# A change to a kernel

A Trainium2 kernel in raw Bass. Each change is traced through the code before it is run; then its result is given, and at the end why.

## The inputs

The reference program's inputs, by name, type and shape:

~~~text
x: float32 [32, 32, 512]
cond_128: float32 [32, 128]
fside_S_0: float32 [32]
L0_cond_weight: float32 [32, 8, 9]
L0_cond_c_weight: float32 [32, 128]
L0_ffn_gate_w: float32 [512, 8]
L0_ffn_up_w: float32 [512, 1024]
L0_ffn_down_w: float32 [1024, 512]
L0_ffn_fc1_w: float32 [512, 256]
L0_ffn_fc2_w: float32 [256, 512]
L0_ffn_expert_w: float32 [256, 256]
L0_ffn_ln_gamma: float32 [512]
L0_ffn_ln_beta: float32 [512]
L1_cond_W0: float32 [128, 128]
L1_cond_b0: float32 [128]
L1_cond_W1: float32 [128, 128]
L1_cond_b1: float32 [128]
L1_cond_W2: float32 [128, 8]
L1_cond_b2: float32 [8]
L1_cond_weight: float32 [8, 32, 32, 1]
L1_cond_bias_k: float32 [8, 32]
L1_ffn_W: float32 [512, 512]
L1_ffn_b: float32 [512]
L1_ffn_Wq: float32 [256, 512]
L1_ffn_Wk: float32 [256, 512]
L1_ffn_A: float32 [8, 16, 512]
L1_ffn_Bm: float32 [8, 512, 16]
~~~

## The kernel

This version passes the check below. Parts that the changes do not touch are left out, as marked.

~~~python
import math
from contextlib import ExitStack
import concourse.bass as bass
from concourse import mybir
F32 = mybir.dt.float32
F32R = mybir.dt.float32r
ALU = mybir.AluOpType
ACT = mybir.ActivationFunctionType
AX_X = mybir.AxisListType.X
P = 128
BANK = 512
def bass_adaln_ffn(
    nc: bass.Bass,
    x: bass.AP,
    cond_128: bass.AP,
    fside_S_0: bass.AP,
    L0_cond_weight: bass.AP,
    L0_cond_c_weight: bass.AP,
    L0_ffn_gate_w: bass.AP,
    L0_ffn_up_w: bass.AP,
    L0_ffn_down_w: bass.AP,
    L0_ffn_fc1_w: bass.AP,
# ... lines 23 to 41 left out
):
    N, C, L = x.shape
    CD = cond_128.shape[1]
    INT = L0_ffn_up_w.shape[1]
    LAT = L0_ffn_fc1_w.shape[1]
    NE = L0_ffn_gate_w.shape[1]
    KT = L0_cond_weight.shape[2]
    CG = L0_cond_weight.shape[1]
    KE, CHID = L1_cond_W2.shape[1], L1_cond_W0.shape[1]
    E, R, _ = L1_ffn_A.shape
    DK = L1_ffn_Wq.shape[0] // E
    EPS = 1e-5
    SPT = P // C
    TILES = N // SPT
    HALVES = 2
    TPH = TILES // HALVES
    NPH = N // HALVES
    TOKH = TPH * P
    PH = L // P
    IC = INT // P
    LC = LAT // P
    G = C // CG
    QW = E * DK
    HH = E * R // 2
    EH = E // 2
    QKW = QW + HH
    NWIN = 3
    XW = P + 2
    NR = 3
    SCALE = 1.0 / math.sqrt(DK)
    assert L == BANK and TOKH == BANK and PH == 4 and C == 32 and KT == 9 and 2 * QKW == 640
    xt_dram = x.rearrange("(t s) c l -> (s c) t l", s=SPT)
    out_dram = out.rearrange("(t s) c l -> (s c) t l", s=SPT)
    with ExitStack() as ctx:
        def sb(name, shape, dt=F32, scope=ctx):
            return scope.enter_context(nc.sbuf_tensor(name, shape, dt))
        def sem(name):
            return ctx.enter_context(nc.semaphore(name))
        PS = ctx.enter_context(nc.psum_tensor("PS", [P, 8, BANK], F32))
        D = [PS[:, b, :] for b in range(4)]
        U = [PS[:, 4, :], PS[:, 5, :]]
        M = [PS[:, 6, :], PS[:, 7, :]]
        QK = [(U[0], U[1]), (M[0], M[1])]
        ident = sb("ident", [P, P])
        ones_r = sb("ones_r", [P, P], F32R)
        ones = sb("ones", [P, P])
        X = sb("X", [P, TILES, L])
        XS = sb("XS", [P, NPH, XW])
        wconv = sb("wconv", [P, NWIN, P])
# ... lines 91 to 97 left out
        ex_lo = sb("ex_lo", [P, LC, L], F32R)
        gate = sb("gate", [P, PH, NE])
        gate_hl = sb("gate_hl", [P, PH, P], F32R)
        logit = sb("logit", [P, TPH, NE])
        gamma = sb("gamma", [P, L])
        rowb = sb("rowb", [P, L])
        B0 = sb("B0", [P, N * C])
        B1 = sb("B1", [P, N * C])
        BD = sb("BD", [P, TILES, P])
        H_hi = sb("H_hi", [P, PH, TOKH], F32R)
        H_lo = sb("H_lo", [P, PH, TOKH], F32R)
        tf = sb("tf", [P, 2, PH, P])
        sbc = sb("sbc", [P, TOKH])
        top = sb("top", [P, TPH, 8])
        ssum = sb("ssum", [P, TPH])
        ssum_hi = sb("ssum_hi", [P, TPH], F32R)
        ssum_lo = sb("ssum_lo", [P, TPH], F32R)
        st6 = sb("st6", [P, 2, 6])
        mv = sb("mv", [P, TPH, 2])
        ve = sb("ve", [P, TPH])
        nhalf = sb("nhalf", [P, 1])
        rstd = sb("rstd", [P, TPH])
        qk_raw = sb("qk_raw", [P, PH, 2, QW])
        qs = sb("qs", [P, QW])
        pr = sb("pr", [P, QW])
        hw = sb("hw", [P, P])
        hwT_hi = sb("hwT_hi", [P, 2, P], F32R)
        hwT_lo = sb("hwT_lo", [P, 2, P], F32R)
        sm = sb("sm", [P, 2, 4, E])
        with ExitStack() as early:
            def se(name, shape):
                return sb(name, shape, F32, early)
# ... lines 130 to 146 left out
            att = se("att", [N, 4, KE])
            attT = se("attT", [KE, N])
            bk = se("bk", [KE, C])
        relu = sb("relu", [P, TOKH])
        ring = sb("ring", [P, NR - 1, 2, TOKH], F32R)
        with ExitStack() as later:
            wk = sb("wk", [KE, C, C], F32, later)
            prod1 = sb("prod1", [KE, N, C], F32, later)
            prod0 = sb("prod0", [CD, N, C], F32, later)
            agg = prod0[0:C]
        ring_last = sb("ring_last", [P, 2, TOKH], F32R)
        R_hi = [ring[:, 0, 0], ring[:, 1, 0], ring_last[:, 0]]
        R_lo = [ring[:, 0, 1], ring[:, 1, 1], ring_last[:, 1]]
        lat_hi = sb("lat_hi", [P, LC, TOKH], F32R)
        lat_lo = sb("lat_lo", [P, LC, TOKH], F32R)
        diag_hi, diag_lo = lat_hi[:, 0], lat_hi[:, 1]
        with ExitStack() as raw:
            up_raw = sb("up_raw", [P, PH, INT], F32, raw)
            dn_raw = sb("dn_raw", [P, IC, L], F32, raw)
            fc_raw = sb("fc_raw", [P, PH, LAT], F32, raw)
            fc2 = sb("fc2", [P, LC, L], F32, raw)
        qkT_hi = sb("qkT_hi", [P, PH, 2, QKW], F32R)
        qkT_lo = sb("qkT_lo", [P, PH, 2, QKW], F32R)
        wT_hi = sb("wT_hi", [P, PH, L], F32R)
        wT_lo = sb("wT_lo", [P, PH, L], F32R)
        bT_hi = sb("bT_hi", [P, L], F32R)
        bT_lo = sb("bT_lo", [P, L], F32R)
        w_raw = XS[:].rearrange("p n w -> p (n w)")[:, 0:PH * L].rearrange("p (c l) -> p c l", c=PH)
        tflat = tf[:].rearrange("p a b c -> p (a b c)")
        a_raw = tflat[:, 0:L].rearrange("p (c q) -> p c q", c=PH)
        b_raw = tflat[:, L:2 * L]
        prod0_hi, prod0_lo = (t[:, 0:2, :].rearrange("p a b -> p (a b)") for t in (H_hi, H_lo))
        prod1_hi, prod1_lo = (dn_lo[0:KE, i:i + 2, :].rearrange("p a b -> p (a b)") for i in (4, 6))
        fc2_hi, fc2_lo = dn_lo[:, 4:6, :], dn_lo[:, 6:8, :]
        exT_hi, exT_lo = (t.rearrange("p (c m) -> p c m", c=LC) for t in (ex_lo[:, 0, :], ex_lo[:, 1, :]))
        ld_c = sem("ld_c")
        ld_fs = sem("ld_fs")
        ld_wc = sem("ld_wc")
        ld_x = [sem(f"ld_x{i}") for i in range(4)]
        ld_ex = sem("ld_ex")
        ld_fc2 = sem("ld_fc2")
        ld_up = [sem(f"ld_up{i}") for i in range(2)]
        ld_fc = sem("ld_fc")
        ld_gate = sem("ld_gate")
        ld_dn = [sem(f"ld_dn{i}") for i in range(2)]
# ... lines 192 to 196 left out
        ld_ab = sem("ld_ab")
# ... lines 198 to 245 left out
        xs_v = sem("xs_v")
        xs_a = sem("xs_a")
        s_conv = sem("s_conv")
        s_tf = sem("s_tf")
        s_Hh = sem("s_Hh")
        s_H = sem("s_H")
        s_gatez = sem("s_gatez")
        s_gateh = sem("s_gateh")
        s_gate = sem("s_gate")
        s_logit = sem("s_logit")
        s_gT = sem("s_gT")
        s_gTs = sem("s_gTs")
        s_gp = sem("s_gp")
        s_top = sem("s_top")
        s_sum = sem("s_sum")
        s_sumh = sem("s_sumh")
        s_suml = sem("s_suml")
        s_diag = sem("s_diag")
        s_diagl = sem("s_diagl")
        s_sbp = sem("s_sbp")
        s_sb = sem("s_sb")
        s_latp = sem("s_latp")
        s_lats = sem("s_lats")
        s_lath = sem("s_lath")
        s_lat = sem("s_lat")
        s_upp = sem("s_upp")
        s_relu = sem("s_relu")
        s_sq = sem("s_sq")
        s_Rh = sem("s_Rh")
        s_R = sem("s_R")
        s_down = sem("s_down")
        s_ffn = sem("s_ffn")
        s_bn = sem("s_bn")
        s_mv = sem("s_mv")
        s_ve = sem("s_ve")
# ... lines 281 to 306 left out
        NG = 2 * PH + 2
        def wg_src(g):
            if g < PH:
                return qk_raw[:, g]
            if g < 2 * PH:
                return w_raw[:, g - PH]
            return a_raw.rearrange("p c (a q) -> p c a q", a=2) if g == 2 * PH else b_raw
        def wg_dst(g, hi):
            if g < PH:
                return (qkT_hi if hi else qkT_lo)[:, g, :, 0:QW]
            if g < 2 * PH:
                return (wT_hi if hi else wT_lo)[:, g - PH]
            if g == 2 * PH:
                return (qkT_hi if hi else qkT_lo)[:, :, :, QW:QKW]
            return (bT_hi if hi else bT_lo)[:]
        def wg_turned(g):
            flat = fc_raw[:].rearrange("p a b -> p (a b)") if g < G0 else qk_raw[:].rearrange("p c a q -> p (c a q)")
            n = (fc_raw.shape[1] * fc_raw.shape[2] if g < G0 else PH * L) // L
            v = flat[:, g % n * L:(g % n + 1) * L]
            if g < PH:
                return v.rearrange("p (a q) -> p a q", a=2)
            return v.rearrange("p (c a q) -> p c a q", c=PH, a=2) if g == 2 * PH else v
        def groups_after(h, c):
            if h == 0:
                return [c - PH] if c >= PH else []
            return {4: [G0], 5: [G0 + 1, G0 + 2], 6: [G0 + 3, G0 + 4], 7: [G0 + 5]}.get(c, [])
        def conv_bank(T):
            return ((U[0], U[1], D[2], D[3]), (U[0], U[1], M[0], M[1]))[T // TPH][T % TPH]
        def mix_bank(T):
            return (M[T] if T < 2 else D[T % TPH]).rearrange("p (c t) -> p c t", c=PH)
        def last_half(i):
            return (D[(TILES - 1) % TPH], D[0])[i][:, i * L // 2:(i + 1) * L // 2]
        def bcast_mid(ap, n):
            return ap.unsqueeze(1).broadcast_to([ap.shape[0], n, *ap.shape[1:]])
        def down_done(eng, i):
            h, c = divmod(i, IC)
            if c == IC - 1:
                eng.wait_ge(s_ffn, TPH * (h + 1))
            else:
                eng.wait_ge(s_down, h * (IC - 1) + c + 1)
        XPARTS = [(0, 1), (1, 2), (2, TPH), (TPH, TILES)]
        def phase_copies(eng, t0, t1):
            for s in range(SPT):
                for j in range(PH):
                    if (PH * s + j < 10) == (eng is nc.vector):
                        last = phase_copy(eng, s, j, t0, t1)
            return last
        def phase_copy(eng, s, j, t0, t1):
            src = X[C * s:C * (s + 1), t0:t1, :].rearrange("p t (m j) -> p t m j", j=PH)[:, :, :, j]
            a, b = t0 % TPH, (t1 - 1) % TPH + 1
            dst = XS[C * j:C * (j + 1), a * SPT:b * SPT, 1:1 + P]\
                .rearrange("p (t s) m -> p t s m", s=SPT)[:, :, s]
            if eng is nc.vector:
                return nc.vector.tensor_copy(dst, src)
            return nc.scalar.activation(dst, src, ACT.Copy)
        @block.sync
        def _(sp):
            def load_x(i):
                t0, t1 = XPARTS[i]
                sp.dma_start(X[:, t0:t1, :], xt_dram[:, t0:t1, :]).then_inc(ld_x[i], 16)
            load_x(0)
            sp.dma_start(c_nat[:], cond_128).then_inc(ld_c, 16)
            load_x(1)
            load_x(2)
            sp.dma_start(fsb[:], fside_S_0.partition_broadcast(P)).then_inc(ld_fs, 16)
            sp.dma_start(exraw[:], L0_ffn_expert_w.rearrange("(c p) m -> p c m", p=P)).then_inc(ld_ex, 16)
            for dst, src in ((W0, L1_cond_W0), (W1, L1_cond_W1), (W2, L1_cond_W2), (bk, L1_cond_bias_k)):
                sp.dma_start(dst[:], src).then_inc(ld_cond, 16)
            for dst, src in ((b0, L1_cond_b0), (b1, L1_cond_b1)):
                sp.dma_start(dst[:], src.rearrange("(p a) -> p a", a=1)).then_inc(ld_cond, 16)
            sp.dma_start(b2[:], L1_cond_b2.partition_broadcast(N)).then_inc(ld_cond, 16)
            sp.dma_start(wk[:], L1_cond_weight.rearrange("k o i a -> k o (i a)")).then_inc(ld_cond, 16)
            sp.dma_start(fc2[:], L0_ffn_fc2_w.rearrange("(c p) l -> p c l", p=P)).then_inc(ld_fc2, 16)
            sp.dma_start(gate[:], L0_ffn_gate_w.rearrange("(m p) e -> m p e", p=PH)).then_inc(ld_gate, 16)
            upv = L0_ffn_up_w.rearrange("(m p) i -> m p i", p=PH)
            sp.dma_start(up_raw[:, :, 0:INT // 2], upv[:, :, 0:INT // 2]).then_inc(ld_up[0], 16)
            sp.dma_start(fc_raw[:], L0_ffn_fc1_w.rearrange("(m p) i -> m p i", p=PH)).then_inc(ld_fc, 16)
            sp.dma_start(up_raw[:, :, INT // 2:INT], upv[:, :, INT // 2:INT]).then_inc(ld_up[1], 16)
            dnv = L0_ffn_down_w.rearrange("(c p) l -> p c l", p=P)
            for i in range(2):
                cs = slice(i * IC // 2, (i + 1) * IC // 2)
                sp.dma_start(dn_raw[:, cs, :], dnv[:, cs, :]).then_inc(ld_dn[i], 16)
            load_x(3)
            sp.dma_start(gamma[:], L0_ffn_ln_gamma.partition_broadcast(P)).then_inc(ld_gb, 16)
            sp.dma_start(rowb[:], L0_ffn_ln_beta.partition_broadcast(P)).then_inc(ld_gb, 16)
            def load_blocks(dst, w, sem_):
                wv = w.rearrange("(j c) (p a r) -> a p c j r", c=C, p=PH, r=C)
                for a in range(PH):
                    for p in range(PH):
                        sp.dma_start(dst[C * a:C * (a + 1), p].rearrange("c (j r) -> c j r", r=C), wv[a, p])\
                            .then_inc(sem_, 16)
            for i, w in enumerate((L1_ffn_Wq, L1_ffn_Wk)):
                load_blocks(qk_raw[:, :, i], w, ld_qk)
            sp.wait_ge(s_conv, TILES)
            load_blocks(w_raw, L1_ffn_W, ld_w)
            sp.wait_ge(s_H, TILES)
            load_blocks(a_raw, L1_ffn_A.rearrange("e r l -> (e r) l"), ld_ab)
            epb = C // R
            for a in range(PH):
                for e in range(epb):
                    bv = L1_ffn_Bm[a * epb + e].rearrange("(j c) r -> c j r", c=C)
                    sp.dma_start(b_raw[C * a:C * (a + 1)].rearrange("c (j e r) -> c j e r", e=epb, r=R)[:, :, e], bv)\
                        .then_inc(ld_ab, 16)
            sp.wait_ge(s_xb, TILES)
            sp.dma_start(rowb[:], L1_ffn_b.partition_broadcast(P)).then_inc(ld_b, 16)
            for T in range(TILES):
                sp.wait_ge(s_fin, T + 1)
                ls = slice(0, L if T < TILES - 1 else L // 2)
                sp.dma_start(out_dram[:, T, ls], X[:, T, ls]).then_inc(s_out, 16)
            sp.wait_ge(s_out, 16 * (TILES + 1))
        @block.gpsimd
        def _(pool):
            nc.gpsimd.memset(ident[:], 0.0).then_inc(s_ident, 1)
            nc.gpsimd.memset(wc_pad[:], 0.0).then_inc(s_zero, 1)
            pool.wait_ge(s_ident, 1)
# ... lines 422 to 433 left out
            nc.gpsimd.tensor_tensor(prod0[:], bcast_mid(cwT[:], N), cT[:].unsqueeze(2).broadcast_to([CD, N, C]),
                                    ALU.mult).then_inc(s_prod0, 1)
            nc.gpsimd.memset(nhalf[:], -0.5)
            nc.gpsimd.memset(gate_hl[:].bitcast(mybir.dt.uint32), 0).then_inc(s_gatez, 1)
            nc.gpsimd.memset(BD[:], 0.0).then_inc(s_zero, 1)
            pool.wait_ge(s_fc2h, 1)
            nc.gpsimd.tensor_tensor(fc2_lo, fc2[:], fc2_hi.bitcast(F32), ALU.subtract).then_inc(s_fc2, 1)
            pool.wait_ge(s_fch, 1)
            nc.gpsimd.tensor_tensor(fc_lo[:], fc_raw[:], fc_hi[:].bitcast(F32), ALU.subtract).then_inc(s_fc, 1)
            def split_dn(c):
                pool.wait_ge(s_dnh, c + 1)
                nc.gpsimd.tensor_tensor(dn_lo[:, c, :], dn_raw[:, c, :], dn_hi[:, c, :].bitcast(F32),
                                        ALU.subtract).then_inc(s_dn, 1)
            split_dn(0)
            pool.wait_ge(s_zero, 3)
# ... lines 449 to 456 left out
            def add_beta(T):
                if T == 0:
                    pool.wait_ge(ld_gb, 32)
                if T % TPH == 0:
                    pool.wait_ge(xs_v, 3 + T // TPH)
                    pool.wait_ge(xs_a, 3 + T // TPH)
                nc.gpsimd.tensor_tensor(X[:, T, :], X[:, T, :], rowb[:], ALU.add).then_inc(s_xb, 1)
            def norm_scale(T):
                t = T % TPH
                pool.wait_ge(s_mv, T + 1)
                if T >= TPH:
                    pool.wait_ge(s_x1, T - TPH + 1)
                nc.gpsimd.tensor_scalar(ve[:, t:t + 1], mv[:, t, 1:2], EPS, 1.0, ALU.add, ALU.mult)\
                    .then_inc(s_ve, 1)
                pool.wait_ge(s_ve, T + 1)
                nc.gpsimd.tensor_tensor(rstd[:, t:t + 1], ve[:, t:t + 1], nhalf[:], ALU.pow).then_inc(s_rstd, 1)
            def add_bias(h):
                for t in range(TPH):
                    T = h * TPH + t
                    pool.wait_ge(s_yp, T + 1)
                    nc.gpsimd.tensor_tensor(X[:, T, :], X[:, T, :], rowb[:], ALU.add).then_inc(s_x1b, 1)
            def group_split(g):
                pool.wait_ge(s_wgh, g + 1)
                nc.gpsimd.tensor_tensor(wg_dst(g, False), wg_turned(g), wg_dst(g, True).bitcast(F32), ALU.subtract)\
                    .then_inc(s_wg, 1)
# ... lines 482 to 499 left out
        def _(act):
            act.dma_start(wc_nat[:], L0_cond_weight).then_inc(ld_wc, 16)
            act.dma_start(cw_nat[:], L0_cond_c_weight).then_inc(ld_c, 16)
            act.wait_ge(s_ones, 1)
            nc.scalar.activation(ones_r[:], ones[:], ACT.Copy).then_inc(s_ones, 1)
            def shift_copies(i):
                act.wait_ge(ld_x[i], 16)
                phase_copies(nc.scalar, *XPARTS[i]).then_inc(xs_a, 1)
            def split_up(c):
                act.wait_ge(ld_up[c // (IC // 2)], 16)
                nc.scalar.activation(up_hi[:, c], up_raw[:, :, c * P:(c + 1) * P], ACT.Copy).then_inc(s_uph, 1)
            def split_dn(c):
                act.wait_ge(ld_dn[c // (IC // 2)], 16)
                nc.scalar.activation(dn_hi[:, c, :], dn_raw[:, c, :], ACT.Copy).then_inc(s_dnh, 1)
            def split_H(T):
                t = T % TPH
                act.wait_ge(s_tf, T + 1)
                nc.scalar.activation(H_hi[:, :, t * P:(t + 1) * P], tf[:, T % 2], ACT.Copy).then_inc(s_Hh, 1)
            def up_relu(i):
                act.wait_ge(s_upp, i + 1)
                if i:
                    act.wait_ge(s_sq, i)
                nc.scalar.activation(relu[:], U[i % 2], ACT.Relu).then_inc(s_relu, 1)
            def up_split(i):
                act.wait_ge(s_sq, i + 1)
                if i >= NR:
                    down_done(act, i - NR)
                nc.scalar.activation(R_hi[i % NR], U[i % 2], ACT.Copy).then_inc(s_Rh, 1)
            def scale_rows(h):
                act.wait_ge(s_sbp, h + 1)
                nc.scalar.activation(sbc[:], M[0], ACT.Copy).then_inc(s_sb, 1)
            def diag_low(h):
                act.wait_ge(s_suml, h + 1)
                for t in range(TPH):
                    last = nc.scalar.activation(diag_lo[:, t * P:(t + 1) * P], ident[:], ACT.Copy,
                                                scale=ssum_lo[:, t:t + 1].bitcast(F32))
                last.then_inc(s_diagl, 1)
            def gate_copy(h):
                act.wait_ge(s_gT, h + 1)
                if h:
                    act.wait_ge(s_lats, LC)
                nc.scalar.activation(sbc[0:2 * NE, :], M[0][0:2 * NE, :], ACT.Copy).then_inc(s_gTs, 1)
            def lat_split(n):
                act.wait_ge(s_lats, n + 1)
                if n == 0:
                    act.wait_ge(s_BD, SPT)
                nc.scalar.activation(lat_hi[:, n % LC], M[(n + 1) % LC], ACT.Copy).then_inc(s_lath, 1)
            def group_split(g):
                act.wait_ge(s_wgt, g + 1)
                nc.scalar.activation(wg_dst(g, True), wg_turned(g), ACT.Copy).then_inc(s_wgh, 1)
            for i in range(3):
                shift_copies(i)
            act.wait_ge(s_prod0, 1)
            nc.scalar.activation(prod0_hi, prod0[:].rearrange("d n o -> d (n o)"), ACT.Copy).then_inc(s_prod0h, 1)
            act.wait_ge(s_exTp, 1)
            nc.scalar.activation(exT_hi.rearrange("p c m -> p (c m)"), M[1], ACT.Copy).then_inc(s_exTh, 1)
            act.wait_ge(ld_fc2, 16)
            nc.scalar.activation(fc2_hi, fc2[:], ACT.Copy).then_inc(s_fc2h, 1)
            act.wait_ge(ld_cond, 16 * 8)
            act.wait_ge(s_c1p, 1)
# ... lines 560 to 570 left out
            for i in range(LC):
                act.wait_ge(s_E2p, i + 1)
                nc.scalar.activation(ex_hi[:, i, :], D[i], ACT.Copy).then_inc(s_E2h, 1)
            act.wait_ge(s_aTp, 1)
            nc.scalar.activation(attT[:], M[0][0:KE, 0:N], ACT.Copy).then_inc(s_aT, 1)
            act.wait_ge(ld_gate, 16)
            act.wait_ge(s_gatez, 1)
            nc.scalar.activation(gate_hl[:, :, 0:NE], gate[:], ACT.Copy).then_inc(s_gateh, 1)
            act.wait_ge(ld_fc, 16)
            nc.scalar.activation(fc_hi[:], fc_raw[:], ACT.Copy).then_inc(s_fch, 1)
            split_up(2)
            split_up(3)
            split_up(4)
            act.wait_ge(s_prod1, 1)
            nc.scalar.activation(prod1_hi, prod1[:].rearrange("k n o -> k (n o)"), ACT.Copy).then_inc(s_prod1h, 1)
            def make_B1():
                for i in range(2):
                    act.wait_ge(s_B1p, i + 1)
                    nc.scalar.activation(B1[:, i * BANK:(i + 1) * BANK], D[2 + i], ACT.Copy).then_inc(s_B1, 1)
            for h in range(HALVES):
                i0 = h * IC
                if h:
                    for t in range(TPH):
                        split_H(TPH + t)
                up_relu(i0)
                if h == 0:
                    gate_copy(h)
                    up_split(i0)
                else:
                    up_split(i0)
                    gate_copy(h)
                up_relu(i0 + 1)
                if h == 0:
                    split_dn(0)
                diag_low(h)
                if h == 0:
                    make_B1()
                scale_rows(h)
                up_split(i0 + 1)
                if h == 0:
                    split_up(5)
                up_relu(i0 + 2)
                up_split(i0 + 2)
                for n in range(LC):
                    if h == 0:
                        split_dn(1 + n)
                        split_up(6 + n)
                    lat_split(h * LC + n)
                for c in range(3, IC):
                    if h == 0:
                        split_dn(c)
                    up_relu(i0 + c)
                    up_split(i0 + c)
                    if h == 0 and c == 3:
                        act.wait_ge(s_conv, TPH)
# ... lines 626 to 628 left out
            def y_split(T):
                t = T % TPH
                act.wait_ge(s_yb, T + 1)
                nc.scalar.activation(H_hi[:, :, t * P:(t + 1) * P],
                                     mix_bank(T), ACT.Copy).then_inc(s_Yh, 1)
            def q_copy(T):
                act.wait_ge(s_qkp, T + 1)
                if T:
                    act.wait_ge(s_pr, T)
                nc.scalar.activation(qs[:], QK[T % 2][0][:, 0:QW], ACT.Copy).then_inc(s_q, 1)
            def exp_scores(T):
                act.wait_ge(s_nmx, T + 1)
                nc.scalar.activation(sm[:, T % 2, 2, :], sm[:, T % 2, 0, :], ACT.Exp, scale=SCALE,
                                     bias=sm[:, T % 2, 1, 1:2], accum_out=sm[:, T % 2, 3, 0:1]).then_inc(s_e, 1)
            def hw_split(T):
                act.wait_ge(s_hwp, T + 1)
                if T >= 2:
                    act.wait_ge(s_res, T - 1)
                nc.scalar.activation(hwT_hi[:, T % 2], QK[T % 2][0][:, 0:P], ACT.Copy).then_inc(s_hwh, 1)
            y_split(0)
            y_split(1)
# ... lines 650 to 668 left out
            hw_split(d)
            act.wait_ge(s_fin, TILES + 1)
            act.dma_start(out_dram[:, d, L // 2:L], X[:, d, L // 2:L]).then_inc(s_out, 16)
        @block.vector
        def _(dve):
            def shift_copies(i):
                dve.wait_ge(ld_x[i], 16)
                phase_copies(nc.vector, *XPARTS[i]).then_inc(xs_v, 1)
            def split_up(c):
                dve.wait_ge(s_uph, c + 1)
                nc.vector.tensor_tensor(up_lo[:, c], up_raw[:, :, c * P:(c + 1) * P], up_hi[:, c].bitcast(F32),
                                        ALU.subtract).then_inc(s_up, 1)
            def add_ctx(T):
                dve.wait_ge(s_conv, T + 1)
                if T == 0:
                    dve.wait_ge(s_B0, 2)
                if T >= 2:
                    dve.wait_ge(s_H, T - 1)
                nc.vector.tensor_tensor(
                    tf[:, T % 2].rearrange("m p (n o) -> m n p o", o=C),
                    conv_bank(T).rearrange("m (n p o) -> m n p o", n=SPT, p=PH),
                    B0[:, T * P:(T + 1) * P].rearrange("m (n o) -> m n o", o=C).unsqueeze(2)
                    .broadcast_to([P, SPT, PH, C]), ALU.add).then_inc(s_tf, 1)
            def split_H(T):
                t = T % TPH
                dve.wait_ge(s_Hh, T + 1)
                hs = slice(t * P, (t + 1) * P)
                nc.vector.tensor_tensor(H_lo[:, :, hs], tf[:, T % 2], H_hi[:, :, hs].bitcast(F32),
                                        ALU.subtract).then_inc(s_H, 1)
            def gate_sum(h):
                dve.wait_ge(s_gp, h + 1)
                parts = M[1][:, 0:TPH * 2 * NE].rearrange("p (t v e) -> p t e v", t=TPH, v=2)
                nc.vector.reduce_sum(logit[:], parts, AX_X).then_inc(s_logit, 1)
                dve.wait_ge(s_logit, h + 1)
                for t in range(TPH):
                    last = nc.vector.max(top[:, t], logit[:, t])
                last.then_inc(s_top, 1)
                dve.wait_ge(s_top, h + 1)
                nc.vector.tensor_tensor(ssum[:].unsqueeze(2), top[:, :, 0:1], top[:, :, 1:2], ALU.add)\
                    .then_inc(s_sum, 1)
                dve.wait_ge(s_sum, h + 1)
                nc.vector.tensor_copy(ssum_hi[:], ssum[:]).then_inc(s_sumh, 1)
                dve.wait_ge(s_sumh, h + 1)
                nc.vector.tensor_tensor(ssum_lo[:], ssum[:], ssum_hi[:].bitcast(F32), ALU.subtract).then_inc(s_suml, 1)
                for t in range(TPH):
                    last = nc.vector.tensor_scalar(diag_hi[:, t * P:(t + 1) * P], ident[:],
                                                   ssum_hi[:, t:t + 1].bitcast(F32), None, ALU.mult)
                last.then_inc(s_diag, 1)
            def up_square(i):
                dve.wait_ge(s_relu, i + 1)
                nc.vector.tensor_tensor(U[i % 2], U[i % 2], relu[:], ALU.mult).then_inc(s_sq, 1)
            def up_split(i):
                dve.wait_ge(s_Rh, i + 1)
                nc.vector.tensor_tensor(R_lo[i % NR], U[i % 2], R_hi[i % NR].bitcast(F32),
                                        ALU.subtract).then_inc(s_R, 1)
            def lat_scale(n):
                dve.wait_ge(s_latp, n + 1)
                dve.wait_ge(s_sb, n // LC + 1)
                b = M[(n + 1) % LC]
                nc.vector.tensor_tensor(b, b, sbc[:], ALU.mult).then_inc(s_lats, 1)
            def lat_split(n):
                dve.wait_ge(s_lath, n + 1)
                nc.vector.tensor_tensor(lat_lo[:, n % LC], M[(n + 1) % LC], lat_hi[:, n % LC].bitcast(F32),
                                        ALU.subtract).then_inc(s_lat, 1)
            def turn_group(g):
                if g == 0:
                    dve.wait_ge(ld_qk, 16 * 2 * PH * PH)
                    dve.wait_ge(s_fc, 1)
                    dve.wait_ge(s_dn, IC // 2)
                elif g == G0:
                    dve.wait_ge(ld_w, 16 * PH * PH)
                    dve.wait_ge(s_dn, IC)
                elif g == 2 * PH:
                    dve.wait_ge(ld_ab, 16 * (PH * PH + E))
                if 2 <= g < G0:
# ... lines 744 to 747 left out
            def norm_stats(T):
                dve.wait_ge(s_ffn, T + 1)
                nc.vector.bn_stats(st6[:, T % 2], D[T % TPH]).then_inc(s_bn, 1)
                dve.wait_ge(s_bn, T + 1)
                if T >= TPH:
                    dve.wait_ge(s_ve, T - TPH + 1)
                nc.vector.bn_aggr(mv[:, T % TPH], st6[:, T % 2]).then_inc(s_mv, 1)
                dve.wait_ge(s_mv, T + 1)
                if T == 0:
                    dve.wait_ge(ld_gb, 32)
                nc.vector.scalar_tensor_tensor(D[T % TPH], D[T % TPH], mv[:, T % TPH, 0:1], gamma[:],
                                               ALU.subtract, ALU.mult).then_inc(s_cen, 1)
            def norm_apply(T):
                dve.wait_ge(s_rstd, T + 1)
                dve.wait_ge(s_cen, T + 1)
                dve.wait_ge(s_xb, T + 1)
                nc.vector.scalar_tensor_tensor(X[:, T, :], D[T % TPH], rstd[:, T % TPH:T % TPH + 1], X[:, T, :],
                                               ALU.mult, ALU.add).then_inc(s_x1, 1)
            nc.vector.memset(ones[:], 1.0).then_inc(s_ones, 1)
            dve.wait_ge(ld_wc, 16)
            dve.wait_ge(s_zero, 1)
            dve.wait_ge(s_gmask, 3)
            nc.vector.tensor_tensor(
                wc_pad[:, PH - 1:PH - 1 + KT, :].rearrange("p k (g i) -> p k g i", g=G),
                wc_nat[:].rearrange("p i k -> p k i").unsqueeze(2).broadcast_to([C, KT, G, CG]),
                gmask[:].unsqueeze(1).unsqueeze(3).broadcast_to([C, KT, G, CG]), ALU.mult).then_inc(s_wcp, 1)
            shift_copies(0)
            dve.wait_ge(s_wcT, 1)
# ... lines 776 to 782 left out
            nc.vector.tensor_tensor(prod0_lo, prod0[:].rearrange("d n o -> d (n o)"), prod0_hi.bitcast(F32),
                                    ALU.subtract).then_inc(s_prod0s, 1)
            dve.wait_ge(s_exTh, 1)
            nc.vector.tensor_tensor(exT_lo.rearrange("p c m -> p (c m)"), M[1],
                                    exT_hi.rearrange("p c m -> p (c m)").bitcast(F32), ALU.subtract).then_inc(s_exT, 1)
            dve.wait_ge(ld_fs, 16)
            for i in range(2):
# ... lines 790 to 804 left out
            dve.wait_ge(s_att, 2)
            nc.vector.tensor_scalar(att[:, 1, :], att[:, 0, :], att[:, 3, 1:2], None, ALU.subtract).then_inc(s_att, 1)
            add_ctx(3)
            split_H(2)
            dve.wait_ge(s_aexp, 1)
            nc.vector.reciprocal(att[:, 3, 2:3], att[:, 3, 0:1]).then_inc(s_att, 1)
            dve.wait_ge(s_att, 4)
            nc.vector.tensor_scalar(att[:, 0, :], att[:, 2, :], att[:, 3, 2:3], None, ALU.mult).then_inc(s_att, 1)
            split_H(3)
            dve.wait_ge(s_E2p, LC)
            for i in range(LC):
                dve.wait_ge(s_E2h, i + 1)
                nc.vector.tensor_tensor(ex_lo[:, i, :], D[i], ex_hi[:, i, :].bitcast(F32),
                                        ALU.subtract).then_inc(s_E2, 1)
            dve.wait_ge(s_gateh, 1)
            nc.vector.tensor_tensor(gate_hl[:, :, NE:2 * NE], gate[:], gate_hl[:, :, 0:NE].bitcast(F32),
                                    ALU.subtract).then_inc(s_gate, 1)
            dve.wait_ge(s_aT, 1)
            nc.vector.tensor_tensor(prod1[:], bcast_mid(bk[:], N), attT[:].unsqueeze(2).broadcast_to([KE, N, C]),
                                    ALU.mult).then_inc(s_prod1, 1)
            split_up(2)
            split_up(3)
            split_up(4)
            def split_prod1():
                dve.wait_ge(s_prod1h, 1)
                nc.vector.tensor_tensor(prod1_lo, prod1[:].rearrange("k n o -> k (n o)"), prod1_hi.bitcast(F32),
                                        ALU.subtract).then_inc(s_prod1s, 1)
            def turn_agg():
                dve.wait_ge(s_AGp, 1)
                for b in range(2):
                    nc.vector.transpose(agg[:, b * (C // 2):(b + 1) * (C // 2), :].rearrange("i o n -> i (o n)"),
                                        D[b][0:C, :]).then_inc(s_agg, 1)
# ... lines 837 to 877 left out
            def y_bias(T):
                dve.wait_ge(s_yp, T + 1)
                b = mix_bank(T)
                nc.vector.tensor_tensor(b, b, bcast_mid(B1[:, T * P:(T + 1) * P], PH), ALU.add).then_inc(s_yb, 1)
            def y_split(T):
                hs = slice(T % TPH * P, (T % TPH + 1) * P)
                dve.wait_ge(s_Yh, T + 1)
                nc.vector.tensor_tensor(H_lo[:, :, hs], mix_bank(T), H_hi[:, :, hs].bitcast(F32),
                                        ALU.subtract).then_inc(s_Y, 1)
            def scores(T):
                s = sm[:, T % 2]
                dve.wait_ge(s_q, T + 1)
                nc.vector.tensor_tensor(pr[:], QK[T % 2][1][:, 0:QW], qs[:], ALU.mult).then_inc(s_pr, 1)
                dve.wait_ge(s_pr, T + 1)
                nc.vector.reduce_sum(s[:, 0, :], pr[:].rearrange("p (e d) -> p e d", e=E), AX_X).then_inc(s_sc, 1)
                dve.wait_ge(s_sc, T + 1)
                nc.vector.reduce_max(s[:, 1, 0:1], s[:, 0, :], AX_X).then_inc(s_mx, 1)
                dve.wait_ge(s_mx, T + 1)
                nc.vector.tensor_scalar(s[:, 1, 1:2], s[:, 1, 0:1], -SCALE, None, ALU.mult).then_inc(s_nmx, 1)
            def weigh(T):
                s = sm[:, T % 2]
# ... lines 899 to 909 left out
            def hw_split(T):
                dve.wait_ge(s_hwh, T + 1)
                nc.vector.tensor_tensor(hwT_lo[:, T % 2], QK[T % 2][0][:, 0:P], hwT_hi[:, T % 2].bitcast(F32),
                                        ALU.subtract).then_inc(s_hwT, 1)
            def finish(T):
                dve.wait_ge(s_res, T + 1)
                dve.wait_ge(s_x1b, T + 1)
                nc.vector.tensor_tensor(X[:, T, :], D[T % TPH], X[:, T, :], ALU.add).then_inc(s_fin, 1)
            def finish_halves(T):
                dve.wait_ge(s_x1b, T + 1)
                for i in range(2):
                    dve.wait_ge(s_res, T + 1 + i)
                    ls = slice(i * L // 2, (i + 1) * L // 2)
                    nc.vector.tensor_tensor(X[:, T, ls], last_half(i), X[:, T, ls], ALU.add).then_inc(s_fin, 1)
# ... lines 924 to 966 left out
        def _(pe):
            def mm3(o, lh, ll, rh, rl, start, stop):
                nc.tensor.matmul(o, lh, rh, start=start, stop=False)
                nc.tensor.matmul(o, lh, rl, start=False, stop=False)
                return nc.tensor.matmul(o, ll, rh, start=False, stop=stop)
            def conv(T):
                if T == TPH:
                    pe.wait_ge(s_R, IC)
                if T == TPH + 2:
                    pe.wait_ge(s_lat, LC)
                for s in range(SPT):
                    for a in range(NWIN):
                        last = nc.tensor.matmul(conv_bank(T)[:, s * P:(s + 1) * P],
                                                XS[:, T % TPH * SPT + s, a:a + P], wconv[:, a],
                                                start=(a == 0), stop=(a == NWIN - 1))
                last.then_inc(s_conv, 1)
            def gate_rows(h):
                if h == 0:
                    pe.wait_ge(s_gate, 1)
                    pe.wait_ge(s_aT, 1)
                else:
                    pe.wait_ge(s_tf, TPH + 3)
                for p in range(PH):
                    nc.tensor.matmul(M[0], gate_hl[:, p], H_hi[:, p], start=(p == 0), stop=False)
                    last = nc.tensor.matmul(M[0], gate_hl[:, p], H_lo[:, p], start=False, stop=(p == PH - 1))
                last.then_inc(s_gT, 1)
            def gate_logits(h):
                pe.wait_ge(s_gTs, h + 1)
                if h == 0:
                    pe.wait_ge(s_exT, 1)
                else:
                    pe.wait_ge(s_tf, TILES)
                for t in range(TPH):
                    last = nc.tensor.transpose(M[1][:, t * 2 * NE:(t + 1) * 2 * NE],
                                               sbc[0:2 * NE, t * P:(t + 1) * P], ident[0:2 * NE, 0:2 * NE])
                last.then_inc(s_gp, 1)
            def up(i, part=None):
                h, c = divmod(i, IC)
                if h == 0:
                    pe.wait_ge(s_up, c + 1)
                if part is None:
                    part = slice(0, TOKH)
                if c < 2:
                    pe.wait_ge(s_H, TPH * h + part.stop // P)
                    pe.wait_ge(s_tf, TPH * h + c + 1)
                if i >= 2:
                    pe.wait_ge(s_R, i - 1)
                for p in range(PH):
                    last = mm3(U[i % 2][:, part], up_hi[:, c, p], up_lo[:, c, p], H_hi[:, p, part],
                               H_lo[:, p, part], p == 0, p == PH - 1)
                if part.stop == TOKH:
                    last.then_inc(s_upp, 1)
            def scale_rows(h):
                pe.wait_ge(s_diag, h + 1)
                pe.wait_ge(s_diagl, h + 1)
                nc.tensor.matmul(M[0], ones_r[:], diag_hi, start=True, stop=False)
                nc.tensor.matmul(M[0], ones_r[:], diag_lo, start=False, stop=True).then_inc(s_sbp, 1)
            def latent(n):
                h, c = divmod(n, LC)
                if c == 0:
                    pe.wait_ge(s_top, h + 1)
                else:
                    pe.wait_ge(s_sb, h + 1)
                if h == 0:
                    pe.wait_ge(s_fc, 1)
                for p in range(PH):
                    last = mm3(M[(n + 1) % LC], fc_hi[:, p, c * P:(c + 1) * P], fc_lo[:, p, c * P:(c + 1) * P],
                               H_hi[:, p], H_lo[:, p], p == 0, p == PH - 1)
                last.then_inc(s_latp, 1)
            def down(i):
                h, c = divmod(i, IC)
                pe.wait_ge(s_R, i + 1)
                if h == 0:
                    pe.wait_ge(s_dn, c + 1)
                for t in range(TPH):
                    if h and c == 0:
                        pe.wait_ge(s_x1, t + 1)
                    if h == 0 and c == 0:
# ... lines 1045 to 1054 left out
            def routed(h):
                pe.wait_ge(s_lat, LC * (h + 1))
                for t in range(TPH):
                    ts = slice(t * P, (t + 1) * P)
                    for c in range(LC):
                        mm3(D[t], lat_hi[:, c, ts], lat_lo[:, c, ts], ex_hi[:, c], ex_lo[:, c], False, False)
            def mix(T):
# ... lines 1062 to 1064 left out
                if T < 2:
                    pe.wait_ge(s_lat, HALVES * LC)
                elif T < TPH:
                    pe.wait_ge(s_x1, TPH + T + 1)
# ... lines 1069 to 1074 left out
            def qk(T):
                ts = slice(T % TPH * P, (T % TPH + 1) * P)
                pe.wait_ge(s_Y, T + 1)
                if T == 0:
                    pe.wait_ge(s_wg, NG)
                if T >= 2:
                    pe.wait_ge(s_hwT, T - 1)
                for a in range(2):
                    for p in range(PH):
                        last = mm3(QK[T % 2][a][:, 0:QKW], H_hi[:, p, ts], H_lo[:, p, ts],
                                   qkT_hi[:, p, a], qkT_lo[:, p, a], p == 0, p == PH - 1)
                last.then_inc(s_qkp, 1)
            def dense(T):
                ts = slice(T % TPH * P, (T % TPH + 1) * P)
                if T < 2:
                    pe.wait_ge(s_x1, TPH + T + 1)
                for p in range(PH):
                    mm3(D[T % TPH], H_hi[:, p, ts], H_lo[:, p, ts], wT_hi[:, p], wT_lo[:, p], p == 0, False)
            def turn_hw(T):
                pe.wait_ge(s_hw, T + 1)
                nc.tensor.transpose(QK[T % 2][0][:, 0:P], hw[:], ident[:]).then_inc(s_hwp, 1)
            def combine(T):
                pe.wait_ge(s_hwT, T + 1)
                mm3(D[T % TPH], hwT_hi[:, T % 2], hwT_lo[:, T % 2], bT_hi[:], bT_lo[:], False, True)\
                    .then_inc(s_res, 1)
            def dense_half(T, i):
                ts = slice(T % TPH * P, (T % TPH + 1) * P)
                ls = slice(i * L // 2, (i + 1) * L // 2)
                if i:
                    pe.wait_ge(s_fin, TILES - TPH + 1)
                for p in range(PH):
                    mm3(last_half(i), H_hi[:, p, ts], H_lo[:, p, ts], wT_hi[:, p, ls], wT_lo[:, p, ls], p == 0, False)
            def combine_half(T, i):
                ls = slice(i * L // 2, (i + 1) * L // 2)
                pe.wait_ge(s_hwT, T + 1)
                mm3(last_half(i), hwT_hi[:, T % 2], hwT_lo[:, T % 2], bT_hi[:, ls], bT_lo[:, ls], False, True)\
                    .then_inc(s_res, 1)
            def turn_expert():
                pe.wait_ge(ld_ex, 16)
                for mc in range(LC):
                    for lc in range(LC):
                        last = nc.tensor.transpose(M[1][:, mc * LAT + lc * P:mc * LAT + (lc + 1) * P],
                                                   exraw[:, lc, mc * P:(mc + 1) * P], ident[:])
                last.then_inc(s_exTp, 1)
# ... lines 1119 to 1128 left out
            nc.tensor.transpose(M[0][:, 0:N], c_nat[:], ident[0:N, 0:N])
            nc.tensor.transpose(M[0][:, N:N + C], cw_nat[:], ident[0:C, 0:C]).then_inc(s_cTp, 1)
            pe.wait_ge(s_wconv, 1)
            pe.wait_ge(s_zero, 2)
# ... lines 1133 to 1139 left out
            for i in range(2):
                bs = slice(i * BANK, (i + 1) * BANK)
                nc.tensor.matmul(D[i], ones_r[:], prod0_hi[:, bs], start=True, stop=False)
                nc.tensor.matmul(D[i], ones_r[:], prod0_lo[:, bs], start=False, stop=True).then_inc(s_B0p, 1)
            pe.wait_ge(ld_cond, 16 * 8)
            pe.wait_ge(s_cT, 1)
            nc.tensor.matmul(M[0][:, 0:N], W0[:], cT[:], start=True, stop=True).then_inc(s_c1p, 1)
            pe.wait_ge(xs_v, 3)
            pe.wait_ge(xs_a, 3)
            conv(2)
            conv(3)
            pe.wait_ge(s_c1, 1)
            nc.tensor.matmul(M[0][:, 0:N], W1[:], h1[:], start=True, stop=True).then_inc(s_c2p, 1)
            pe.wait_ge(s_exT, 1)
            pe.wait_ge(s_fc2, 1)
            pe.wait_ge(s_B0, 2)
            for lc in range(LC):
# ... lines 1157 to 1161 left out
                if lc == 0:
                    pe.wait_ge(s_c2, 1)
                    nc.tensor.matmul(M[0][0:N, 0:KE], h2[:], W2[:], start=True, stop=True).then_inc(s_lgp, 1)
            def turn_att():
                pe.wait_ge(s_att, 5)
                nc.tensor.transpose(M[0][0:KE, 0:N], att[:, 0, :], ident[0:N, 0:N]).then_inc(s_aTp, 1)
            def mixing():
                pe.wait_ge(s_aT, 1)
                pe.wait_ge(s_E2, LC)
                wf = wk[:].rearrange("k o i -> k (o i)")
                for b in range(2):
                    last = nc.tensor.matmul(D[b][0:N, :], attT[:], wf[:, b * BANK:(b + 1) * BANK],
                                            start=True, stop=True)
                last.then_inc(s_AGp, 1)
            def mixing_bias():
                pe.wait_ge(s_prod1s, 1)
                pe.wait_ge(s_tf, TPH)
                for i in range(2):
                    bs = slice(i * BANK, (i + 1) * BANK)
                    nc.tensor.matmul(D[2 + i], ones_r[0:KE, :], prod1_hi[:, bs], start=True, stop=False)
                    nc.tensor.matmul(D[2 + i], ones_r[0:KE, :], prod1_lo[:, bs], start=False, stop=True)\
                        .then_inc(s_B1p, 1)
            for h in range(HALVES):
# ... lines 1185 to 1187 left out
                    for t in range(TPH):
                        conv(TPH + t)
                for i in (h * IC, h * IC + 1):
                    up(i, slice(0, TOKH // 2))
                if h == 0:
                    turn_att()
                up(h * IC, slice(TOKH // 2, TOKH))
                if h == 0:
                    mixing()
                gate_rows(h)
                up(h * IC + 1, slice(TOKH // 2, TOKH))
                gate_logits(h)
                if h == 0:
                    mixing_bias()
                up(h * IC + 2)
                scale_rows(h)
                for n in range(LC):
                    latent(h * LC + n)
                for c in range(IC):
                    down(h * IC + c)
                    if c == 1:
                        routed(h)
                    if c + 3 < IC:
                        up(h * IC + c + 3)
                    if h and IC - 3 <= c < IC - 1:
                        mix(c - IC + 3)
            qk(0)
            qk(1)
            dense(0)
            mix(2)
            turn_hw(0)
            dense(1)
            combine(0)
            mix(3)
            for T in range(1, TILES - 3):
                qk(T + 1)
                turn_hw(T)
# ... lines 1225 to 1242 left out
_INS = ['x', 'cond_128', 'fside_S_0', 'L0_cond_weight', 'L0_cond_c_weight', 'L0_ffn_gate_w', 'L0_ffn_up_w',
# ... lines 1244 to 1246 left out
_OUTS = [((32, 32, 512), 'float32')]
def kernel(**inputs):
# ... lines 1249 to 1254 left out
    for name in _INS:
        a = _np.ascontiguousarray(inputs[name])
        arrays[f"in_{name}_dram"] = a
        args.append(nc.dram_tensor(f"in_{name}_dram", a.shape, _mybir.dt.from_np(a.dtype), kind="ExternalInput").ap())
    for i, (shape, dtype) in enumerate(_OUTS):
        dt = _mybir.dt.from_np(_np.dtype(dtype))
        args.append(nc.dram_tensor(f"out_{i}_dram", shape, dt, kind="ExternalOutput").ap())
# ... lines 1262 to 1266 left out
~~~

## The check

Each version is built for the chip and then run in the instruction-level simulator with its race detector on. The run must end, and the outputs must be finite and agree with the reference within bounds. A version can fail by a data race, a semaphore race, a deadlock, NaN or inf, wrong values, a read of memory that it has not written, or a refusal by the build. The simulator fills memory that was never written with NaN and refuses most reads of bytes that still belong to an earlier tile.

## Change 1, to the kernel above

~~~diff
--- before.py
+++ after.py
@@ -72,6 +72,7 @@
     assert L == BANK and TOKH == BANK and PH == 4 and C == 32 and KT == 9 and 2 * QKW == 640
     xt_dram = x.rearrange("(t s) c l -> (s c) t l", s=SPT)
     out_dram = out.rearrange("(t s) c l -> (s c) t l", s=SPT)
+    sum_rows = nc.dram_tensor("sum_rows", [HALVES, P, TPH], F32, kind="Internal").ap()
     with ExitStack() as ctx:
         def sb(name, shape, dt=F32, scope=ctx):
             return scope.enter_context(nc.sbuf_tensor(name, shape, dt))
@@ -110,8 +111,6 @@
         sbc = sb("sbc", [P, TOKH])
         top = sb("top", [P, TPH, 8])
         ssum = sb("ssum", [P, TPH])
-        ssum_hi = sb("ssum_hi", [P, TPH], F32R)
-        ssum_lo = sb("ssum_lo", [P, TPH], F32R)
         st6 = sb("st6", [P, 2, 6])
         mv = sb("mv", [P, TPH, 2])
         ve = sb("ve", [P, TPH])
@@ -159,7 +158,6 @@
         R_lo = [ring[:, 0, 1], ring[:, 1, 1], ring_last[:, 1]]
         lat_hi = sb("lat_hi", [P, LC, TOKH], F32R)
         lat_lo = sb("lat_lo", [P, LC, TOKH], F32R)
-        diag_hi, diag_lo = lat_hi[:, 0], lat_hi[:, 1]
         with ExitStack() as raw:
             up_raw = sb("up_raw", [P, PH, INT], F32, raw)
             dn_raw = sb("dn_raw", [P, IC, L], F32, raw)
@@ -173,6 +171,7 @@
         bT_lo = sb("bT_lo", [P, L], F32R)
         w_raw = XS[:].rearrange("p n w -> p (n w)")[:, 0:PH * L].rearrange("p (c l) -> p c l", c=PH)
         tflat = tf[:].rearrange("p a b c -> p (a b c)")
+        glog = tflat[0:2 * NE, 0:TOKH]
         a_raw = tflat[:, 0:L].rearrange("p (c q) -> p c q", c=PH)
         b_raw = tflat[:, L:2 * L]
         prod0_hi, prod0_lo = (t[:, 0:2, :].rearrange("p a b -> p (a b)") for t in (H_hi, H_lo))
@@ -258,11 +257,7 @@
         s_gp = sem("s_gp")
         s_top = sem("s_top")
         s_sum = sem("s_sum")
-        s_sumh = sem("s_sumh")
-        s_suml = sem("s_suml")
-        s_diag = sem("s_diag")
-        s_diagl = sem("s_diagl")
-        s_sbp = sem("s_sbp")
+        s_sumw = sem("s_sumw")
         s_sb = sem("s_sb")
         s_latp = sem("s_latp")
         s_lats = sem("s_lats")
@@ -399,7 +394,7 @@
                 load_blocks(qk_raw[:, :, i], w, ld_qk)
             sp.wait_ge(s_conv, TILES)
             load_blocks(w_raw, L1_ffn_W, ld_w)
-            sp.wait_ge(s_H, TILES)
+            sp.wait_ge(s_gp, HALVES)
             load_blocks(a_raw, L1_ffn_A.rearrange("e r l -> (e r) l"), ld_ab)
             epb = C // R
             for a in range(PH):
@@ -525,20 +520,19 @@
                 if i >= NR:
                     down_done(act, i - NR)
                 nc.scalar.activation(R_hi[i % NR], U[i % 2], ACT.Copy).then_inc(s_Rh, 1)
-            def scale_rows(h):
-                act.wait_ge(s_sbp, h + 1)
-                nc.scalar.activation(sbc[:], M[0], ACT.Copy).then_inc(s_sb, 1)
-            def diag_low(h):
-                act.wait_ge(s_suml, h + 1)
-                for t in range(TPH):
-                    last = nc.scalar.activation(diag_lo[:, t * P:(t + 1) * P], ident[:], ACT.Copy,
-                                                scale=ssum_lo[:, t:t + 1].bitcast(F32))
-                last.then_inc(s_diagl, 1)
+            def store_sums(h):
+                act.wait_ge(s_sum, h + 1)
+                act.dma_start(sum_rows[h], ssum[:]).then_inc(s_sumw, 16)
+            def spread_sums(h):
+                act.wait_ge(s_sumw, 16 * (h + 1))
+                if h:
+                    act.wait_ge(s_lats, LC)
+                act.dma_start(sbc[:], sum_rows[h].rearrange("p t -> (p t)").partition_broadcast(P)).then_inc(s_sb, 16)
             def gate_copy(h):
                 act.wait_ge(s_gT, h + 1)
                 if h:
-                    act.wait_ge(s_lats, LC)
-                nc.scalar.activation(sbc[0:2 * NE, :], M[0][0:2 * NE, :], ACT.Copy).then_inc(s_gTs, 1)
+                    act.wait_ge(s_gp, h)
+                nc.scalar.activation(glog, M[0][0:2 * NE, :], ACT.Copy).then_inc(s_gTs, 1)
             def lat_split(n):
                 act.wait_ge(s_lats, n + 1)
                 if n == 0:
@@ -602,11 +596,11 @@
                 up_relu(i0 + 1)
                 if h == 0:
                     split_dn(0)
-                diag_low(h)
+                store_sums(h)
                 if h == 0:
                     make_B1()
-                scale_rows(h)
                 up_split(i0 + 1)
+                spread_sums(h)
                 if h == 0:
                     split_up(5)
                 up_relu(i0 + 2)
@@ -704,16 +698,10 @@
                     last = nc.vector.max(top[:, t], logit[:, t])
                 last.then_inc(s_top, 1)
                 dve.wait_ge(s_top, h + 1)
+                if h:
+                    dve.wait_ge(s_sumw, 16 * h)
                 nc.vector.tensor_tensor(ssum[:].unsqueeze(2), top[:, :, 0:1], top[:, :, 1:2], ALU.add)\
                     .then_inc(s_sum, 1)
-                dve.wait_ge(s_sum, h + 1)
-                nc.vector.tensor_copy(ssum_hi[:], ssum[:]).then_inc(s_sumh, 1)
-                dve.wait_ge(s_sumh, h + 1)
-                nc.vector.tensor_tensor(ssum_lo[:], ssum[:], ssum_hi[:].bitcast(F32), ALU.subtract).then_inc(s_suml, 1)
-                for t in range(TPH):
-                    last = nc.vector.tensor_scalar(diag_hi[:, t * P:(t + 1) * P], ident[:],
-                                                   ssum_hi[:, t:t + 1].bitcast(F32), None, ALU.mult)
-                last.then_inc(s_diag, 1)
             def up_square(i):
                 dve.wait_ge(s_relu, i + 1)
                 nc.vector.tensor_tensor(U[i % 2], U[i % 2], relu[:], ALU.mult).then_inc(s_sq, 1)
@@ -723,9 +711,9 @@
                                         ALU.subtract).then_inc(s_R, 1)
             def lat_scale(n):
                 dve.wait_ge(s_latp, n + 1)
-                dve.wait_ge(s_sb, n // LC + 1)
-                b = M[(n + 1) % LC]
-                nc.vector.tensor_tensor(b, b, sbc[:], ALU.mult).then_inc(s_lats, 1)
+                dve.wait_ge(s_sb, 16 * (n // LC + 1))
+                b = M[(n + 1) % LC].rearrange("m (t q) -> m t q", t=TPH)
+                nc.vector.tensor_tensor(b, b, sbc[:].rearrange("m (q t) -> m t q", t=TPH), ALU.mult).then_inc(s_lats, 1)
             def lat_split(n):
                 dve.wait_ge(s_lath, n + 1)
                 nc.vector.tensor_tensor(lat_lo[:, n % LC], M[(n + 1) % LC], lat_hi[:, n % LC].bitcast(F32),
@@ -998,7 +986,7 @@
                     pe.wait_ge(s_tf, TILES)
                 for t in range(TPH):
                     last = nc.tensor.transpose(M[1][:, t * 2 * NE:(t + 1) * 2 * NE],
-                                               sbc[0:2 * NE, t * P:(t + 1) * P], ident[0:2 * NE, 0:2 * NE])
+                                               glog[:, t * P:(t + 1) * P], ident[0:2 * NE, 0:2 * NE])
                 last.then_inc(s_gp, 1)
             def up(i, part=None):
                 h, c = divmod(i, IC)
@@ -1016,17 +1004,12 @@
                                H_lo[:, p, part], p == 0, p == PH - 1)
                 if part.stop == TOKH:
                     last.then_inc(s_upp, 1)
-            def scale_rows(h):
-                pe.wait_ge(s_diag, h + 1)
-                pe.wait_ge(s_diagl, h + 1)
-                nc.tensor.matmul(M[0], ones_r[:], diag_hi, start=True, stop=False)
-                nc.tensor.matmul(M[0], ones_r[:], diag_lo, start=False, stop=True).then_inc(s_sbp, 1)
             def latent(n):
                 h, c = divmod(n, LC)
                 if c == 0:
-                    pe.wait_ge(s_top, h + 1)
+                    pe.wait_ge(s_logit, h + 1)
                 else:
-                    pe.wait_ge(s_sb, h + 1)
+                    pe.wait_ge(s_gTs, h + 1)
                 if h == 0:
                     pe.wait_ge(s_fc, 1)
                 for p in range(PH):
@@ -1200,7 +1183,6 @@
                 if h == 0:
                     mixing_bias()
                 up(h * IC + 2)
-                scale_rows(h)
                 for n in range(LC):
                     latent(h * LC + n)
                 for c in range(IC):
~~~

### Trace

1. Hunks in order.
- A DRAM tensor `sum_rows` [2, 128, 4] is added.
- `ssum_hi`, `ssum_lo` and the `diag_hi, diag_lo` view of `lat_hi` go.
- `glog` = `tflat[0:2*NE, 0:TOKH]` is added, over `tf[:, 0]`.
- Five semaphores go and `s_sumw` comes.
- SP's wait before the `a_raw` loads becomes `s_gp >= 2`.
- ACT: `store_sums` and `spread_sums` replace `diag_low` and `scale_rows`. `gate_copy` writes `glog`, and the spread sits after `up_split(i0 + 1)`.
- DVE: `gate_sum` ends at `ssum` with a wait on `s_sumw`. `lat_scale` waits for multiples of 16 and uses permuted views.
- PE: `gate_logits` reads `glog`, `scale_rows` goes, and `latent` waits on `s_logit` or `s_gTs`.

2. Layout of the sums. `ssum[q, t]` belongs to token t*128 + q. `sum_rows[h]` stored as (p t) puts it at q*4 + t, and the broadcast gives every partition `sbc[m, q*4+t]`. `lat_scale` reads `"m (q t) -> m t q"`, so position (t, q) takes `sbc[q*4+t]`, and b viewed as `"m (t q)"` is token t*128 + q. For t=1, q=0 that is element 1 of sbc against column 128 of the bank. These match. The value is the fp32 sum itself, where it used to be a hi+lo pair.

3. Legality. `tensor_tensor` takes one PSUM and one SBUF input, both fp32 and 128x4x128, and writes fp32 to PSUM. The Trainium skill's PSUM page allows one PSUM tensor input on VectorE. The stride of 4 floats only costs speed. Both DMAs have DRAM on one side and SBUF on the other, from the ACT queue, with no cast. `partition_broadcast` on a 1-D DRAM view is the form used for `gamma`. `glog` starts at partition 0, as `ident` does.

4. DRAM round trip. Could the broadcast read rows before they have landed? `store_sums` increments `s_sumw` by 16, and `spread_sums` waits `16 * (h + 1)` before issue. The DMA page of the Trainium skill says that only the full completion count orders a dependent DMA, and this wait asks for it. The two halves use separate DRAM rows.

5. `ssum` reuse. `store_sums(0)` reads `ssum` while DVE goes on. The rewrite in `gate_sum(1)` follows `dve.wait_ge(s_sumw, 16)`. The second store needs `s_sum >= 2`, which comes after that wait, so its increments cannot help to meet the value 16. ACT's own wait for 16 also precedes the second issue.

6. `sbc` reuse. At h=0 the DMA is its only writer, since `gate_copy` no longer touches it. `lat_scale(0)` and `lat_scale(1)` wait for `s_sb >= 16`. At h=1 the DMA is issued after `act.wait_ge(s_lats, LC)`; with LC=2 both readers have finished and both waits for 16 have passed. `lat_scale(2)` and `lat_scale(3)` wait for 32. There is no mixture of increments here.

7. `glog` at h=0. It overlays `tf[:, 0]`, last filled by T=2. `gate_copy(0)` waits for `s_gT >= 1`. Before `gate_rows(0)`, PE ran `up(0, slice(256, 512))`, which waits for `s_H >= 4`, so both engines' `split_H` reads of `tf` are finished. The next writer, `add_ctx(4)`, waits for `s_conv >= 5`. `conv(4)` follows the transposes on PE, whose matmuls complete in program order according to the Trainium skill's TensorE page. DVE has also waited `s_gp >= 1` in `gate_sum(0)`.

8. `glog` at h=1. T=6 uses `tf[:, 0]`. `up(IC, slice(256, 512))` waits for `s_H >= 8` ahead of `gate_rows(1)`, so `s_gT >= 2` covers the add and both splits. The old transposes are covered by `act.wait_ge(s_gp, 1)`. The rows `gate_logits(1)` reads are ordered by `s_gTs >= 2`.

9. `a_raw` and `b_raw` overwrite `tf[:, 0]` and `tf[:, 1]`. Does dropping `s_H >= TILES` expose T=7 in `tf[:, 1]`? `s_gp >= 2` comes after `gate_rows(1)`, hence after `s_H >= 8`, and it also follows the reads of `glog`. SP feeds nothing needed for `s_gp` 2 after this point, so it makes no cycle.

10. Banks M. `latent(0)` and `latent(2)` write M[1]. Its reader is `reduce_sum`, which increments `s_logit`, and that is the new wait. `latent(1)` and `latent(3)` write M[0]. With the diagonal matmuls gone its reader is `gate_copy`, and `s_gTs >= h + 1` covers it. At h=1, `gate_rows(1)` still waits for `s_tf >= 7` for the M[0] convolution output, and `gate_logits(1)` for `s_tf >= 8`. DVE scaling M[1] while PE fills M[0] touches different banks.

11. `lat_hi` without the diagonals. It lies on memory freed by `later`: ring_last 4096 B covers `wk`, lat_hi 4096 B covers `prod1`, and lat_lo covers `prod0`/`agg`. `lat_split(0)` follows `s_lats`, thus `latent(0)`, thus `mixing_bias`, which waited for `s_prod1s`. The explicit `s_BD` wait covers `agg`. At h=1, `lat_split(2)` depends on `latent(2)`, which follows `routed(0)` on PE. Removing two small buffers ahead of this shifts the whole stack alike.

12. Waits lost on PE. The old `s_diagl`/`s_sb` waits also implied that ACT had finished `make_B1`, which reads D[2] and D[3], before `down(0)` writes them. `down` has its own `if h == 0 and c == 0:` branch inside the loop over t. Its body is left out, so this stays unproved; such a branch is where a guard for the D banks would sit. No printed line shows a fault.

13. Deadlock. On ACT, `store_sums(0)` waits for `s_sum`, earlier in `gate_sum` than the old `s_suml` was. `make_B1` needs `mixing_bias`, after `gate_logits`; PE needs nothing from the store. `up_split(i0 + 1)` needs `s_sq`, and now precedes the spread. A cycle would need DVE to place `lat_scale(0)` before `up_square(1)`. The DVE sequence is left out, but `latent(0)` follows `up(2)` on PE, so such an order would be odd. At h=1 the `down_done` waits concern half 0 only, and PE's half 0 is complete.

14. Weighing. The riskiest new access is `gate_copy` writing `glog` over `tf[:, 0]` at h=1. It is closed by `pe.wait_ge(s_H, TPH * h + part.stop // P)` ahead of `gate_rows`, passed on through `s_gT`. The reuse of `sbc` is closed by `s_lats >= LC`. What remains is the hidden guard in `down` and the hidden DVE order. The forecast is that the version passes; should it fail, a race on D[2]/D[3] would be likeliest.

Verdict before the run: it passes the check (chance of passing: 85 in 100).

### Result

The version passed the check. It also gave the right result on a Trainium2 chip.

## Why change 1 passed

A near version failed with a data race:

~~~text
RaceCondition: Single-core race (core 0)
WRITE(tf) without proper synchronization with prior op WRITE(tf) which is Activation instruction #93, but this WRITE is only synchronized with Activation instructions through #90. The current op is SDMA packets on HWDGE queue of SP (qSPDynamicHW) engines 0,1,2,3,4,5,6,7,8,9,10,11,12,13,14,15 (#72 on engine 0).
Prior Instruction I-490 : ACT Activation wait:S[s_gp]>=1 out=[dt.float32@tf_set:[[1024, 16], [1, 512]]] in=[dt.float32@PS_set+3072:[[4096, 16], [1, 512]], 0, 1, 0] func=ActivationFunctionType.Copy  update:S[s_gTs]++1
[cut]
~~~

From that version to this one:

~~~diff
--- before.py
+++ after.py
@@ -395,5 +395,5 @@
             sp.wait_ge(s_conv, TILES)
             load_blocks(w_raw, L1_ffn_W, ld_w)
-            sp.wait_ge(s_H, TILES)
+            sp.wait_ge(s_gp, HALVES)
             load_blocks(a_raw, L1_ffn_A.rearrange("e r l -> (e r) l"), ld_ab)
             epb = C // R
~~~

The easiest place to break was the new overlay of `glog` on `tf[:, 0]`. SP later loads `a_raw` over the same bytes. In the kernel before the change `gate_copy` wrote `sbc`, so `sp.wait_ge(s_H, TILES)` covered the uses of `tf` by the add and the splits. After the move, `gate_copy(1)` writes `tf` and the PE transposes read it, both later than `s_H` reaching 8.

The near version kept the old wait. The message names an SP queue DMA writing `tf` against I-490, an ACT Copy with `wait:S[s_gp]>=1`, 16 partitions by 512, updating `s_gTs`. That is `gate_copy(1)`, ACT #93; the DMA was ordered only through #90.

This version has `sp.wait_ge(s_gp, HALVES)`. `s_gp` reaches 2 on the last transpose of `gate_logits(1)`, which follows `pe.wait_ge(s_gTs, h + 1)`, so both the copy and its readers are finished. `gate_rows(1)` follows `up(IC, ...)` with `s_H >= 8`, so the old protection is kept as well. The rule comes from the message and the code: a DMA overwrite issued by SP must wait on something that follows the last access of the bytes by the compute engines. The full check and the chip run passed.

The trace in hindsight. The forecast was right. Step 9 decided it: it found `s_gp >= 2` to follow both `s_H >= 8` and "the reads of `glog`", although step 14 ranked the `gate_copy` write first.
Step 12 is false in "The old `s_diagl`/`s_sb` waits also implied": `diag_low(h)` stands before `make_B1()` on ACT, so only `s_sb`, from `scale_rows` after it, implied that.
Step 13 is false in "the `down_done` waits concern half 0 only": that holds up to `i0 + 2` (IC + 2 - 3 = IC - 1); `up_split(IC + 3)` waits on down IC, in half 1. The spread comes earlier, so no cycle follows.
Step 12 rested on the hidden body in `down`, and step 13 on the hidden DVE order; the simulator run shows no race and no deadlock there.

To carry over. When a scratch buffer is moved onto bytes that a later DMA overwrites, check that the DMA's wait follows the new last writer and reader of those bytes, not only the old users.
